# A change to a kernel

A Trainium2 kernel in raw Bass. Each change is traced through the code before it is run; then its result is given, and at the end why.

## The inputs

From the reference program:

~~~python
kernel_name = 'mk_lm_tower_d1_tok_ids512_r4_60e75c'
~~~

The reference program's inputs, by name, type and shape:

~~~text
x: int32 [32, 128]
L0_tok_token_emb: float32 [128, 128]
L0_tok_time_lin_w: float32 [64]
L0_tok_time_lin_b: float32 [64]
L0_tok_time_w: float32 [64]
L0_tok_time_b: float32 [64]
L0_tok_vel_w1: float32 [64]
L0_tok_vel_b1: float32 [64]
L0_tok_vel_w2: float32 [128, 64]
L0_tok_vel_b2: float32 [128]
L0_tok_vel_ln_g: float32 [128]
L0_tok_vel_ln_b: float32 [128]
L0_tok_dur_lin_w: float32 [64]
L0_tok_dur_lin_b: float32 [64]
L0_tok_dur_w: float32 [64]
L0_tok_dur_b: float32 [64]
L0_attn_W_qkv: float32 [128, 384]
L0_attn_b_qkv: float32 [384]
L0_attn_W_proj: float32 [128, 128]
L0_attn_b_proj: float32 [128]
L0_ffn_Ws: float32 [128, 8]
L0_ffn_bs: float32 [8]
L0_ffn_W1: float32 [8, 128, 512]
L0_ffn_b1: float32 [8, 512]
L0_ffn_W2: float32 [8, 512, 128]
L0_ffn_b2: float32 [8, 128]
~~~

## The kernel

This version passes the check below. Parts that the changes do not touch are left out, as marked.

~~~python
from contextlib import ExitStack
import concourse.bass as bass
import numpy as np
from concourse import mybir
ALU = mybir.AluOpType
ACT = mybir.ActivationFunctionType
AX = mybir.AxisListType
F32 = mybir.dt.float32
I32 = mybir.dt.int32
U32 = mybir.dt.uint32
BF16 = mybir.dt.bfloat16
F16 = mybir.dt.float16
P = 128
D = 128
H = 8
DH = D // H
HALF = D // 2
E = 8
F = 512
FC = F // P
TOKENS = 32 * 128
# ... lines 22 to 24 left out
ROWS = VOCAB + 1
TILES = -(-ROWS // P)
LAST = ROWS - (TILES - 1) * P
QUARTER = 32
BIAS_ROWS = 2 * QUARTER + 1
PAIRS = TILES // 2
# ... lines 31 to 35 left out
STEPS = TILES + E - 1
WIDE = D + 2
JOBS = TOKENS // P
MM_JOBS = 20
DMA_JOBS = JOBS - MM_JOBS
MM_TOKENS = MM_JOBS * P
# ... lines 42 to 48 stand in the diff
PHASE_ROWS = 7
DATA_ROWS = 4
def vocabulary_rows():
# ... lines 52 to 71 left out
def build(nc, x_dma, x_mm, phases, vel, vel_scale, consts, token_emb, weights, rows, w1, w2, b2, out):
    rows_by_expert = nc.dram_tensor("rows_by_expert", [TILES * P, WIDE], F32)
    row_places = nc.dram_tensor("row_places", [P * TILES, 1], U32)
    table_rows = nc.dram_tensor("table_rows", [(TILES - 1) * P + LAST_OUT, D], F32)
# ... lines 76 to 83 stand in the diff
        def sb(name, shape, dt=F32):
            return ctx.enter_context(nc.sbuf_tensor(name, shape, dt))
        def sem(name):
            return ctx.enter_context(nc.semaphore(name))
# ... lines 88 to 102 left out
        rw = sb("rw", [BIAS_ROWS, 3 * D + D + E])
        rest = sb("rest", [BIAS_ROWS, 3 * D + E])
        part = sb("part", [BIAS_ROWS, 3 * D + E], BF16)
# ... lines 106 to 119 stand in the diff
        h = sb("h", [P, TILES, D])
        turns = sb("turns", [P, TILES, D])
        frac = sb("frac", [P, TILES, D])
# ... lines 123 to 127 left out
        rstd2 = sb("rstd2", [P, TILES, 1])
# ... lines 129 to 136 left out
        wide_rows = sb("wide_rows", [P, TILES, WIDE])
        h2, pmax = wide_rows[:, :, 0:D], wide_rows[:, :, D:D + 1]
        x2 = sb("x2", [P, TILES, D])
# ... lines 140 to 157 stand in the diff
        source = sb("source", [P, TILES, 1])
        source_int = sb("source_int", [P, TILES, 1], U32)
        last_source = sb("last_source", [3 * QUARTER, 1])
# ... lines 161 to 164 left out
        step_expert = sb("step_expert", [1, STEPS], I32)
        sort_pick = sb("sort_pick", [P, TILES, ROWS], BF16)
        acc = sb("acc", [P, TILES, WIDE])
        acc_rows = acc[:, :, 0:D]
        acc_high = acc.rearrange("p t n -> p (t n)").bitcast(BF16).rearrange("p (t n two) -> p t n two", two=2, n=WIDE)[:, :, 0:D, 1]
        row_id = acc[:, :, D + 1:]
        hit = sb("hit", [P, STEPS, TILES])
        step_weight = sb("step_weight", [P, STEPS, 1])
        xT = sb("xT", [P, TILES, P])
        act_hid = sb("act_hid", [P, 2, FC, P])
# ... lines 175 to 181 stand in the diff
        tok_tile = sb("tok_tile", [P, DMA_JOBS])
        tok = sb("tok", [P, DMA_JOBS], U32)
# ... lines 184 to 189 left out
        ps = ctx.enter_context(nc.psum_tensor("ps", [P, 8, 512], F32))
        ps_phase = [ps[:, g, :].rearrange("p (t n) -> p t n", t=2)[:, :, 0:D + HALF] for g in range(PAIRS)]
        ps_vel = ps[:, 4, 0:P]
        ps_zv = [ps[:, g, :].rearrange("p (t k n) -> p t k n", t=2, k=2) for g in range(PAIRS)]
        ps_o = [ps[:, g, 0:2 * P].rearrange("p (t n) -> p t n", n=P) for g in range(PAIRS)]
        ps_turn = [ps[:, PAIRS + g, 0:2 * P].rearrange("p (t n) -> p t n", n=P) for g in range(PAIRS)]
        ps_gate_wb = ps[:, 6, 256:256 + 2 * E].rearrange("p (k e) -> p k e", e=E)
# ... lines 197 to 212 stand in the diff
        vel_out = sem("vel_out")
        frac_done = sem("frac_done")
# ... lines 215 to 219 left out
        x1_done = sem("x1_done")
# ... lines 221 to 239 left out
        x2_done = sem("x2_done")
# ... lines 241 to 246 left out
        lshift_done = sem("lshift_done")
        lexp_done = sem("lexp_done")
        onehot_done = sem("onehot_done")
        upper_done = sem("upper_done")
        less_done = sem("less_done")
        pmax_done = sem("pmax_done")
# ... lines 253 to 257 left out
        gelu_done = sem("gelu_done")
        down_done = sem("down_done")
        y_read = sem("y_read")
        tab_done = sem("tab_done")
# ... lines 262 to 265 left out
        x2_rest_done = sem("x2_rest_done")
        x2_high_done = sem("x2_high_done")
        x2_mid_done = sem("x2_mid_done")
        x2_low_done = sem("x2_low_done")
# ... lines 270 to 272 left out
        steps_done = sem("steps_done")
        source_cast = sem("source_cast")
        places_out = sem("places_out")
        tail_zeroed = sem("tail_zeroed")
        sort_ps = sem("sort_ps")
        acc_in = sem("acc_in")
        last_ids = sem("last_ids")
        high_done = sem("high_done")
        rest_done = sem("rest_done")
        mid_done = sem("mid_done")
        low_done = sem("low_done")
        table_out = sem("table_out")
        tok_places = sem("tok_places")
        DMA_PARTS = ((0, 4), (4, 8), (8, DMA_JOBS - 1), (DMA_JOBS - 1, DMA_JOBS))
        rows_got = [sem(f"rows_got{i}") for i in range(len(DMA_PARTS))]
        out_done = sem("out_done")
        ctx.enter_context(nc.allow_low_precision("sums of small whole numbers are exact"))
        def last_rows(t):
            return P if t < TILES - 1 else LAST
        block = ctx.enter_context(nc.Block())
        @block.sync
        def _(sp):
            sp.dma_start(ph_in[:, :], phases[:, :]).then_inc(phases_in, 16)
            sp.dma_start(rw[:, :], rows[:, :]).then_inc(rw_in, 16)
            sp.dma_start(h[:, 0, :], token_emb[:, :]).then_inc(emb_in, 16)
            sp.dma_start(w[:, :], weights[:, :]).then_inc(w_in, 16)
            sp.dma_start(con[:, :, :], consts[:, :, :]).then_inc(con_in, 16)
# ... lines 300 to 321 stand in the diff
            for t in range(TILES):
                n = P if t < TILES - 1 else LAST_OUT
                sp.wait_ge(tab_done, t + 1)
                sp.dma_start(table_rows.ap()[t * P:t * P + n, :], acc[0:n, t, 0:D]).then_inc(table_out, 16)
            for c, (a, b) in enumerate(DMA_PARTS):
                sp.wait_ge(rows_got[c], (b - a) * 16)
                sp.dma_start(out[0:DMA_TOKENS, :].rearrange("(p j) n -> p j n", p=P)[:, a:b, :],
                             got[:, a:b, :]).then_inc(out_done, 16)
            sp.wait_ge(out_done, 16 * (len(DMA_PARTS) + MM_BANKS))
        @block.gpsimd
        def _(pool):
            seq = [0]
            def then(ins):
                seq[0] += 1
                ins.then_inc(pool_seq, 1)
# ... lines 337 to 345 stand in the diff
                      allow_small_or_imprecise_dtypes=True)
            pool.iota(wide_rows[:, :, D + 1], [[P, TILES]], base=0, channel_multiplier=1,
                      allow_small_or_imprecise_dtypes=True)
            pool.memset(last3[:, :], 0.0)
            pool.memset(x3_last[:, :], 0.0)
            pool.memset(last_source[:, :], -1.0)
            pool.memset(last_id[:, :], -1.0)
            pool.memset(xT[:, TILES - 1, :], 0.0)
# ... lines 354 to 359 stand in the diff
                pool.wait_ge(var_done, n_var[0])
                k = at.stop - at.start
                then(pool.tensor_scalar(ve[0:n, at, 0], m[0:n, at, 1], EPS, 0.0, ALU.add, ALU.add))
                pool.tensor_tensor(r[0:n, at, 0], ve[0:n, at, 0], neg_half[0:n, 0:k], ALU.pow).then_inc(rstd_done, 1)
            def residual(i, g):
                a = slice(2 * g, 2 * g + 2)
                pool.wait_ge(x1_done, i + 1)
                pool.tensor_tensor(hx[:, a, :], h[:, a, :], x1[:, a, :], ALU.add).then_inc(hx_done, 1)
            def pair_root(g, m, r):
                inverse_root(P, slice(2 * g, 2 * g + 2), m, r)
# ... lines 370 to 378 stand in the diff
            def split(i):
                g = PAIR_ORDER[i]
                a = slice(2 * g, 2 * g + 2)
                if i:
                    pool.wait_ge(x2_low_done, i)
# ... lines 384 to 390 stand in the diff
                                             x2_mid[0:LAST, TILES - 1, :], ALU.subtract)
                ins.then_inc(x2_low_done, 1)
            for i in range(PAIRS):
                split(i)
            pool.wait_ge(source_done, 1)
            pool.tensor_copy(source_int[:, :, :], source[:, :, :]).then_inc(source_cast, 1)
            pool.wait_ge(source_cast, 1)
            pool.wait_ge(pmax_done, 1)
            pool.wait_ge(h2_done, PAIRS)
            for t in range(TILES):
                n = last_rows(t)
                pool.indirect_dma_start(
                    out=rows_by_expert.ap()[:, :], out_offset=bass.IndirectOffsetOnAxis(ap=source_int[0:n, t, :], axis=0),
                    in_=wide_rows[0:n, t, :], in_offset=None).then_inc(rows_sorted, 16)
            pool.wait_ge(tok_done, 1)
            pool.wait_ge(places_out, 16)
            for j in range(DMA_JOBS):
# ... lines 408 to 413 stand in the diff
                for j in range(a, b):
                    pool.indirect_dma_start(
                        out=got[:, j, :], out_offset=None, in_=table_rows.ap()[:, :],
                        in_offset=bass.IndirectOffsetOnAxis(ap=tok_place[:, j:j + 1], axis=0)).then_inc(rows_got[c], 16)
        @block.scalar
        def _(act):
            act.dma_start(vel_in[:, :], vel[:, :]).then_inc(vel_loaded, 16)
            act.wait_ge(zeros_set, 1)
            act.activation(scratch[:, 0:1], zeros[0:1, 0:1], ACT.Gelu)
            act.wait_ge(vel_loaded, 16)
            act.activation(vel_hid[0:HALF, VEL_AT:VEL_AT + N_VEL], vel_n, ACT.Gelu,
                           bias=vel_b1, scale=vel_w1).then_inc(vel_hidden, 1)
            act.activation(scratch[:, 1:2], zeros[0:1, 0:1], ACT.Sin)
            def sines(i):
# ... lines 428 to 430 left out
                ins = act.activation(h[:, a:b, c:], frac[:, a:b, c:], ACT.Sin, scale=TWO_PI_BELOW)
                if c == HALF:
                    act.wait_ge(phases_done, i + 1)
                    ins = act.activation(h[:, a:b, 0:HALF], ps_phase[g][:, a - 2 * g:, D:], ACT.Copy)
                ins.then_inc(sines_done, 1)
# ... lines 436 to 439 left out
            act.activation(second[2 * QUARTER:, :], rest[2 * QUARTER:, :], ACT.Copy).then_inc(bias_second, 1)
            sines(1)
            act.activation(bias3[QUARTER:2 * QUARTER, :], rest[QUARTER:2 * QUARTER, :], ACT.Copy).then_inc(bias_done, 1)
            def x1T_copy(i, g):
                act.wait_ge(x1T_ps, i + 1)
                act.activation(x1T[:, 2 * g:2 * g + 2, :], ps_turn[g], ACT.Copy).then_inc(x1T_done, 1)
# ... lines 446 to 449 left out
            def attT_copy(i, g):
                act.wait_ge(attT_ps, i + 1)
                act.activation(attT[:, 2 * g:2 * g + 2, :], ps_turn[g], ACT.Copy).then_inc(attT_done, 1)
            def h2T_copy(i, g):
                act.wait_ge(h2T_ps, i + 1)
                act.activation(h2T[:, 2 * g:2 * g + 2, :], ps_turn[g], ACT.Copy).then_inc(h2T_done, 1)
            x1T_copy(0, PAIR_ORDER[0])
            sines(2)
            act.activation(scratch[:, 2:3], zeros[0:1, 0:1], ACT.Exp)
            for step, i in ((x1T_copy, 1), (exps, 0), (exps, 1), (x1T_copy, 2), (attT_copy, 0), (exps, 2),
# ... lines 460 to 496 stand in the diff
                act.activation(xT.rearrange("p t n -> p (t n)")[:, a:b], ps_sort[i], ACT.Copy).then_inc(xT_done, 1)
            def gelu(b):
                act.wait_ge(up_done, b + 1)
                if b >= 2:
# ... lines 501 to 527 stand in the diff
                    for k in range(3):
# ... lines 529 to 540 stand in the diff
                act.activation(made[:, a:b, :], ps[:, PICK_BANKS[c], :].rearrange("p (j n) -> p j n", n=D),
                               ACT.Copy).then_inc(made_done, 1)
# ... lines 543 to 546 left out
        def _(pe):
# ... lines 548 to 552 left out
            pe.wait_ge(phases_in, 16)
            pe.wait_ge(cols_scaled, 1)
            for g in PAIR_ORDER:
                a, b, c = SINE_TILES[g]
                for t in range(a, b):
                    mm = pe.matmul(ps_phase[g][:, t - 2 * g, c:], row_basis[:, (t - 1) * P:t * P], phase_cols[:, c:],
                                   start=True, stop=True)
                mm.then_inc(phases_done, 1)
# ... lines 561 to 563 left out
            pe.wait_ge(consts_set, 1)
            pe.wait_ge(bias_done, 2)
            def x1_turn(i, g):
                if i == 0:
                    pe.wait_ge(con_in, 16)
                pe.wait_ge(x1_done, i + 1)
                for t in range(2):
                    mm = pe.transpose(ps_turn[g][:, t, :], x1[:, 2 * g + t, :], ident)
                mm.then_inc(x1T_ps, 1)
                bias = b_zv.rearrange("p (t m) -> p t m", t=1)
                pe.matmul(ps_zv[g].rearrange("p t k n -> p t (k n)"), ones_bf[0:BIAS_ROWS, :],
                          bias.broadcast_to([BIAS_ROWS, 2, 2 * D]), start=True, stop=False, skip_group_check=True)
            def scores(i, g):
# ... lines 577 to 579 left out
                for t in range(2):
                    mm = pe.matmul(ps_zv[g][:, t, :, :].rearrange("p k n -> p (k n)"), x1T[:, 2 * g + t, :],
# ... lines 582 to 598 left out
            def h2_turn(i, g):
                keep_warm(1)
                pe.wait_ge(h2_done, i + 1)
                for t in range(2):
                    mm = pe.transpose(ps_turn[g][:, t, :], h2[:, 2 * g + t, :], ident)
                mm.then_inc(h2T_ps, 1)
            def gate(i, g):
# ... lines 606 to 608 left out
                for t in range(2 * g, 2 * g + 2):
                    mm = pe.matmul(ps_gate[:, t, :], h2T[:, t, :], gate_wb[:, 0, :], start=True, stop=True)
                if i == PAIRS - 1:
                    mm.then_inc(gate_done, 1)
            def idle(i, g):
                keep_warm((1, 4)[i])
            def gate_weights(i, g):
                pe.matmul(ps_gate_wb[:, 1, :], ones_bf[0:BIAS_ROWS, :], b_gate, start=True, stop=True)
                pe.wait_ge(w_in, 16)
# ... lines 618 to 625 left out
            pe.wait_ge(onehot_done, 1)
# ... lines 627 to 631 left out
            for s in range(1, TILES + 1):
                mm = pe.matmul(ps_rank[:, :, s:TILES + 1, :], ones_bf[:, :], both(onehot[:, 0:TILES + 1 - s, :],
                               TILES + 1 - s), start=False, stop=False, skip_group_check=True)
            pe.wait_ge(less_done, 1)
            for s in range(TILES):
                mm = pe.matmul(ps_rank[:, 1, :, :], ones_bf[:, :],
# ... lines 638 to 724 stand in the diff
        def _(dve):
            seq = [0]
            def then(ins):
                seq[0] += 1
                ins.then_inc(dve_seq, 1)
                dve.wait_ge(dve_seq, seq[0])
            def tick(ins):
                seq[0] += 1
                ins.then_inc(dve_seq, 1)
# ... lines 734 to 741 left out
            dve.wait_ge(phases_in, 16)
            dve.tensor_scalar(phase_cols[0:DATA_ROWS, 0:D], phase_cols[0:DATA_ROWS, 0:D], float(1 / (2 * np.pi)), None,
                              ALU.mult).then_inc(cols_scaled, 1)
            def fraction(i):
# ... lines 746 to 750 left out
                dve.tensor_tensor(frac[:, a:b, c:], phase, turns[:, a:b, c:], ALU.subtract).then_inc(frac_done, 1)
            def stat(src, m, g):
                for t in (2 * g, 2 * g + 1):
                    ins = dve.bn_stats(stats[:, t, :], src[:, t, :])
                then(ins)
                for t in (2 * g, 2 * g + 1):
                    ins = dve.bn_aggr(m[:, t, :], stats[:, t, :])
                ins.then_inc(var_done, 1)
            def norm(src, m, r, dst, done, g):
                for t in (2 * g, 2 * g + 1):
                    ins = dve.tensor_scalar(dst[:, t, :], src[:, t, :], m[:, t, 0:1], r[:, t, :],
# ... lines 762 to 819 left out
            dve.tensor_tensor(w[:, D:2 * D], w[:, 0:D], w[:, D:2 * D], ALU.subtract).then_inc(wz_done, 1)
# ... lines 821 to 834 left out
            dve.wait_ge(scale_in, 16)
# ... lines 836 to 840 left out
            dve.wait_ge(con_in, 16)
            dve.tensor_scalar(center[:, :], ident, -1 / D, None, ALU.add).then_inc(center_done, 1)
            def gate_copy(i, g):
                dve.wait_ge(gate_ready, 1)
                dve.tensor_copy(gate_wb[:, :, :], ps_gate_wb).then_inc(gate_copied, 1)
            for step, i in ((shift, 1), (norm1, 2), (weigh, 0), (share, 0), (weigh, 1), (shift, 2), (share, 1),
                            (gate_copy, 0), (weigh, 2), (share, 2),
# ... lines 848 to 877 stand in the diff
            counted = tick(dve.tensor_tensor(past[:, :, :],
                                             row_no.rearrange("p (t e) -> p t e", e=1).broadcast_to(grid),
                                             ps_rank[:, 1, TILES:, 0:E - 1].broadcast_to(grid), ALU.is_ge))
            after(placed)
            dve.tensor_reduce(source[:, :, :], place[:, :, :], AX.X, ALU.add).then_inc(source_done, 1)
# ... lines 883 to 888 stand in the diff
                else:
                    dve.wait_ge(last_sources, 1)
                    ins = dve.tensor_scalar(sort_pick[0:3 * QUARTER, t, a:b], place_no[0:3 * QUARTER, a:b],
                                            last_source[:, :], None, ALU.is_equal)
                ins.then_inc(sort_picks, 1)
# ... lines 894 to 900 left out
            counted = tick(dve.tensor_reduce(step_tile[:, :, :], begun[:, :, :], AX.X, ALU.add))
            sort_picking(SORT_ORDER[2], 0, SORT_EARLY)
            after(counted)
            dve.tensor_tensor(step_expert[:, :], step_less_tile[0:1, :, 0], step_tile[:, :, 0], ALU.subtract
# ... lines 905 to 912 stand in the diff
            then(dve.tensor_scalar(tok_tile[:, :], tok_tile[:, :], ROUND, ROUND, ALU.add, ALU.subtract))
            then(dve.tensor_scalar(tok_row[:, :], tok_row[:, :], float(TILES), None, ALU.mult))
# ... lines 915 to 923 stand in the diff
            def step_weights():
                grid = [P, STEPS, TILES]
                dve.wait_ge(acc_in, 16)
                then(dve.tensor_tensor(hit[:, :, :], step_less_tile[:, :, :],
                                       sorted_expert.rearrange("p t a -> p a t").broadcast_to(grid), ALU.is_equal))
                then(dve.tensor_tensor(hit[:, :, :], hit[:, :, :],
# ... lines 930 to 939 stand in the diff
                if b < E:
# ... lines 941 to 947 stand in the diff
                    weighed[0] = tick(ins)
                else:
                    ins.then_inc(tab_done, 1)
            def rest_and_low(t):
                n = last_rows(t)
                dve.wait_ge(tab_done, t + 1)
# ... lines 954 to 982 stand in the diff
                                          ALU.mult, ALU.add))
            dve.wait_ge(down_done, STEPS)
            dve.scalar_tensor_tensor(acc[:, t, 0:D], ps_y[b % 2], step_weight[:, b, :], acc[:, t, 0:D],
                                     ALU.mult, ALU.add).then_inc(tab_done, 1)
            rest_and_low(t)
            for t in range(TILES):
                picking(t, FIRST_TOKENS, MM_TOKENS)
def kernel(**inputs):
    import numpy as _np
    import concourse.bacc as _bacc
# ... lines 993 to 1012 left out
    w1 = _np.zeros((P, E, F + FC), f32)
# ... lines 1014 to 1033 left out
    for name in arrays:
        arrays[name] = _np.ascontiguousarray(arrays[name])
        args.append(nc.dram_tensor(name, arrays[name].shape, mybir.dt.from_np(arrays[name].dtype),
                                   kind="ExternalInput").ap())
    args.append(nc.dram_tensor("out", (TOKENS, D), F32, kind="ExternalOutput").ap())
# ... lines 1039 to 1041 left out
~~~

## The check

Each version is built for the chip and then run in the instruction-level simulator with its race detector on. The run must end, and the outputs must be finite and agree with the reference within bounds. A version can fail by a data race, a semaphore race, a deadlock, NaN or inf, wrong values, a read of memory that it has not written, or a refusal by the build. The simulator fills memory that was never written with NaN and refuses most reads of bytes that still belong to an earlier tile.

## Change 1, to the kernel above

~~~diff
--- before.py
+++ after.py
@@ -42,7 +42,7 @@
 DMA_TOKENS = DMA_JOBS * P
 MM_BANK = 4
 MM_BANKS = MM_JOBS // MM_BANK
-FIRST_TOKENS = 2 * MM_BANK * P
+FIRST_TOKENS = MM_BANK * P
 LAST_OUT = QUARTER
 TWO_PI_BELOW = 6.283185
 ROUND = 1.5 * 2.0 ** 23
@@ -76,8 +76,9 @@
     SORT_ORDER = (0, 1, 4, 2, 3, 5)
     SORT_PARTS = ((0, P), (P, 2 * P), (2 * P, 4 * P), (4 * P, ROWS))
     SORT_EARLY = 2 * P
-    WEIGHED = {5: (0, 3), 6: (3, 6), 7: (6, 8)}
+    WEIGHED = {5: (0, 2), 6: (2, 5), 7: (5, 8)}
     WEIGHED.update((b, (b, b + 1)) for b in range(8, STEPS - 1))
+    STAGED = {0: (4, 5), 2: (6, 7, 8), 3: (9, 10, 11)}
     SINE_TILES = ((1, 2, HALF), (2, 4, 0), (4, 6, HALF))
     PAIR_ORDER = (0, 2, 1)
     with ExitStack() as ctx:
@@ -106,14 +107,17 @@
         second = sb("second", [BIAS_ROWS, 3 * D + E], BF16)
         bias3 = sb("bias3", [BIAS_ROWS, 3 * D + E], BF16)
         b_zv, b_proj, b_gate = bias3[:, 0:2 * D], bias3[:, 2 * D:3 * D], bias3[:, 3 * D:]
-        w1_now = sb("w1_now", [P, STEPS, F + FC])
+        w1_sb = sb("w1_sb", [P, E, F + FC])
+        w1_now = sb("w1_now", [P, STEPS - 2, F + FC])
+        w1_step = [w1_sb[:, 0, :]] + [w1_now[:, k, :] for k in range(STEPS - 2)] + [w1_sb[:, E - 1, :]]
         w2_sb = sb("w2_sb", [P, E, FC, D])
         b2_sb = sb("b2_sb", [P, E, D])
         zeros = sb("zeros", [P, 4 * P + 4], BF16)
         ones_bf = sb("ones_bf", [P, P], BF16)
         upper_bf = sb("upper_bf", [P, P], BF16)
         neg_half = sb("neg_half", [P, 2])
-        tie_rank = sb("tie_rank", [P, E])
+        tie_rank = sb("tie_rank", [P, TILES, E])
+        tie_less = sb("tie_less", [P, TILES, E])
         row_no = sb("row_no", [P, TILES])
         place_no = sb("place_no", [P, ROWS], F16)
         step_less_tile = sb("step_less_tile", [P, STEPS, TILES])
@@ -140,18 +144,15 @@
         x2_high = x2.rearrange("p t d -> p (t d)").bitcast(BF16).rearrange("p (t d two) -> p t d two", two=2, d=D)[:, :, :, 1]
         x2_rest = sb("x2_rest", [P, TILES, D])
         x2_mid = x2_rest.rearrange("p t d -> p (t d)").bitcast(BF16).rearrange("p (t d two) -> p t d two", two=2, d=D)[:, :, :, 1]
-        x3 = sb("x3", [P, 3, TILES, D], BF16)
+        x2_low = sb("x2_low", [P, TILES, D], BF16)
         x3_last = sb("x3_last", [3 * QUARTER, D], BF16)
         h2T = sb("h2T", [P, TILES, P])
         center = sb("center", [P, P])
         gate_wb = sb("gate_wb", [P, 2, E])
-        logits = sb("logits", [P, TILES, E])
         lmax = sb("lmax", [P, TILES, 1])
         lshift = sb("lshift", [P, TILES, E])
         lexp = sb("lexp", [P, TILES, E])
         lsum = sb("lsum", [P, TILES, 1])
-        best = sb("best", [P, TILES, E])
-        omax = sb("omax", [P, TILES, 1])
         onehot = sb("onehot", [P, TILES, E], BF16)
         less = sb("less", [P, TILES, E], BF16)
         place = sb("place", [P, TILES, E])
@@ -175,7 +176,7 @@
         y = sb("y", [P, STEPS, D])
         tab_rest = sb("tab_rest", [P, TILES, D])
         tab_mid = tab_rest.rearrange("p t d -> p (t d)").bitcast(BF16).rearrange("p (t d two) -> p t d two", two=2, d=D)[:, :, :, 1]
-        tab3 = sb("tab3", [P, TILES - 1, 3, D], BF16)
+        tab_low = sb("tab_low", [P, TILES - 1, D], BF16)
         last3 = sb("last3", [3 * QUARTER, D], BF16)
         last_id = sb("last_id", [3 * QUARTER, 1])
         tok_row = sb("tok_row", [P, DMA_JOBS])
@@ -197,16 +198,20 @@
         ps_gate = ps[:, 6, 0:TILES * E].rearrange("p (t e) -> p t e", e=E)
         ps_rank = ps[:, 6, 64:64 + 2 * (TILES + 1) * E].rearrange("p (k t e) -> p k t e", k=2, e=E)
         ps_idle = ps[:, 7, :]
+        logits = ps[:, 0, 256:256 + TILES * E].rearrange("p (t e) -> p t e", e=E)
+        best = ps[:, 0, 320:320 + TILES * (E + 1)].rearrange("p (t e) -> p t e", e=E + 1)
+        omax = ps[:, 0, 384:384 + TILES].rearrange("p (t e) -> p t e", e=1)
         ps_sort = [ps[:, bank, 0:b - a] for bank, (a, b) in zip((0, 1, 6, 7), SORT_PARTS)]
         ps_hid = [ps[:, i, :].rearrange("p (c n) -> p c n", n=P) for i in (2, 3)]
         ps_y = [ps[:, i, 0:P] for i in (4, 5)]
         PICK_BANKS = (0, 1, 6, 7, 2)
-        phases_in, vel_loaded, scale_in, con_in, emb_in, w_in, rw_in, w2_in, b2_in, tok_loaded, mm_loaded = (
+        phases_in, vel_loaded, scale_in, con_in, emb_in, w_in, rw_in, w1_in, w2_in, b2_in, tok_loaded, mm_loaded = (
             sem(n) for n in ("phases_in", "vel_loaded", "scale_in", "con_in", "emb_in", "w_in", "rw_in",
-                             "w2_in", "b2_in", "tok_loaded", "mm_loaded"))
-        w1_in = [sem(f"w1_in{k}") for k in range(STEPS)]
+                             "w1_in", "w2_in", "b2_in", "tok_loaded", "mm_loaded"))
+        w1_staged = sem("w1_staged")
         zeros_set = sem("zeros_set")
         consts_set = sem("consts_set")
+        ties_set = sem("ties_set")
         cols_scaled = sem("cols_scaled")
         phases_done = sem("phases_done")
         vel_hidden = sem("vel_hidden")
@@ -300,22 +305,15 @@
             sp.dma_start(vel_gb[:, :, :], vel_scale[:, :, :]).then_inc(scale_in, 16)
             sp.dma_start(tok_in[:, :], x_dma[:, :]).then_inc(tok_loaded, 16)
             sp.dma_start(mm_in[:, :], x_mm.broadcast_to([P, MM_TOKENS])).then_inc(mm_loaded, 16)
-            sp.dma_start(w1_now[:, 0, :], w1[:, 0, :]).then_inc(w1_in[0], 16)
+            sp.dma_start(w1_sb[:, :, :], w1[:, :, :]).then_inc(w1_in, 16)
             sp.dma_start(w2_sb[:, :, :, :], w2[:, :, :, :]).then_inc(w2_in, 16)
-            sp.dma_start(w1_now[:, STEPS - 1, :], w1[:, E - 1, :]).then_inc(w1_in[STEPS - 1], 16)
             sp.dma_start(b2_sb[:, :, :], b2.broadcast_to([P, E, D])).then_inc(b2_in, 16)
             sp.wait_ge(zeros_set, 1)
             sp.dma_start(rows_by_expert.ap()[ROWS:, :], zeros.bitcast(F32)[0:TILES * P - ROWS, 0:WIDE]
                          ).then_inc(tail_zeroed, 16)
-            sp.wait_ge(steps_done, 1)
-            for k in range(1, STEPS - 1):
-                e = sp.value_load(step_expert[0:1, k:k + 1], min_val=max(0, k - TILES + 1), max_val=min(k, E - 1))
-                sp.dma_start(w1_now[:, k, :], w1[:, bass.ds(e, 1), :].rearrange("p a n -> p (a n)")
-                             ).then_inc(w1_in[k], 16)
-                if k == 2:
-                    sp.wait_ge(source_cast, 1)
-                    sp.dma_start(row_places.rearrange("(p t) n -> p (t n)", p=P),
-                                 source_int[:, :, 0]).then_inc(places_out, 16)
+            sp.wait_ge(source_cast, 1)
+            sp.dma_start(row_places.rearrange("(p t) n -> p (t n)", p=P),
+                         source_int[:, :, 0]).then_inc(places_out, 16)
             sp.wait_ge(tail_zeroed, 16)
             sp.wait_ge(rows_sorted, TILES * 16)
             sp.dma_start(acc[:, :, :], rows_by_expert.rearrange("(t p) n -> p t n", p=P)).then_inc(acc_in, 16)
@@ -337,9 +335,8 @@
                 pool.wait_ge(pool_seq, seq[0])
             pool.memset(neg_half[:, :], -0.5)
             pool.memset(ones_bf[:, :], 1.0)
-            pool.memset(onehot[:, TILES - 1, :], 0.0)
-            pool.memset(less[:, TILES - 1, :], 0.0)
-            pool.iota(tie_rank[:, :], [[-1, E]], base=E, channel_multiplier=0, allow_small_or_imprecise_dtypes=True)
+            pool.memset(tie_rank[:, TILES - 1, :], 0.0)
+            pool.memset(tie_less[:, TILES - 1, :], float(2 * E))
             pool.iota(place_no[:, :], [[1, ROWS]], base=0, channel_multiplier=0,
                       allow_small_or_imprecise_dtypes=True)
             pool.iota(step_less_tile[:, :, :], [[1, STEPS], [-1, TILES]], base=0, channel_multiplier=0,
@@ -354,6 +351,11 @@
             pool.iota(row_no[:, :], [[P, TILES]], base=0, channel_multiplier=1,
                       allow_small_or_imprecise_dtypes=True).then_inc(consts_set, 1)
             pool.wait_ge(consts_set, 1)
+            for tie in (tie_rank, tie_less):
+                for a, b, n in ((0, TILES - 1, P), (TILES - 1, TILES, LAST)):
+                    ins = pool.iota(tie[0:n, a:b, :], [[0, b - a], [-1, E]], base=E, channel_multiplier=0,
+                                    allow_small_or_imprecise_dtypes=True)
+                ins.then_inc(ties_set, 1)
             n_var = [0]
             def inverse_root(n, at, m, r):
                 n_var[0] += 1
@@ -370,9 +372,10 @@
             pair_root(PAIR_ORDER[0], mv, rstd)
             pair_root(PAIR_ORDER[1], mv, rstd)
             inverse_root(HALF, slice(TILES, TILES + 1), mv, rstd)
+            pool.wait_ge(x1_done, 2)
             residual(0, PAIR_ORDER[0])
+            residual(1, PAIR_ORDER[1])
             pair_root(PAIR_ORDER[2], mv, rstd)
-            residual(1, PAIR_ORDER[1])
             residual(2, PAIR_ORDER[2])
             for g in PAIR_ORDER:
                 pair_root(g, mv2, rstd2)
@@ -384,7 +387,7 @@
                 pool.wait_ge(x2_done, i + 1)
                 pool.tensor_tensor(x2_rest[:, a, :], x2[:, a, :], x2_high[:, a, :], ALU.subtract).then_inc(x2_rest_done, 1)
                 pool.wait_ge(x2_rest_done, i + 1)
-                ins = pool.tensor_tensor(x3[:, 2, a, :], x2_rest[:, a, :], x2_mid[:, a, :], ALU.subtract)
+                ins = pool.tensor_tensor(x2_low[:, a, :], x2_rest[:, a, :], x2_mid[:, a, :], ALU.subtract)
                 if g == PAIRS - 1:
                     then(ins)
                     ins = pool.tensor_tensor(x3_last[2 * QUARTER:2 * QUARTER + LAST, :], x2_rest[0:LAST, TILES - 1, :],
@@ -408,6 +411,14 @@
                 pool.indirect_dma_start(
                     out=tok_place[:, j:j + 1], out_offset=None, in_=row_places.ap()[:, :],
                     in_offset=bass.IndirectOffsetOnAxis(ap=tok[:, j:j + 1], axis=0)).then_inc(tok_places, 16)
+            for t in range(TILES - 1):
+                pool.wait_ge(tab_done, t + 1)
+                pool.tensor_tensor(tab_rest[:, t, :], acc_rows[:, t, :], acc_high[:, t, :], ALU.subtract
+                                   ).then_inc(rest_done, 1)
+                pool.wait_ge(rest_done, t + 1)
+                pool.tensor_tensor(tab_low[:, t, :], tab_rest[:, t, :], tab_mid[:, t, :], ALU.subtract
+                                   ).then_inc(low_done, 1)
+                pool.wait_ge(low_done, t + 1)
             pool.wait_ge(tok_places, DMA_JOBS * 16)
             pool.wait_ge(table_out, TILES * 16)
             for c, (a, b) in enumerate(DMA_PARTS):
@@ -460,37 +471,24 @@
                             (attT_copy, 1), (attT_copy, 2), (h2T_copy, 0), (h2T_copy, 1), (h2T_copy, 2)):
                 step(i, PAIR_ORDER[i])
             def x2_high_copy(i):
-                g = PAIR_ORDER[i]
-                a = slice(2 * g, 2 * g + 2)
                 act.wait_ge(x2_done, i + 1)
-                ins = act.activation(x3[:, 0, a, :], x2_high[:, a, :], ACT.Copy)
-                if g == PAIRS - 1:
-                    ins = act.activation(x3_last[0:LAST, :], x2_high[0:LAST, TILES - 1, :], ACT.Copy)
-                ins.then_inc(x2_high_done, 1)
+                act.activation(x3_last[0:LAST, :], x2_high[0:LAST, TILES - 1, :], ACT.Copy).then_inc(x2_high_done, 1)
             def x2_mid_copy(i):
-                g = PAIR_ORDER[i]
-                a = slice(2 * g, 2 * g + 2)
                 act.wait_ge(x2_rest_done, i + 1)
-                ins = act.activation(x3[:, 1, a, :], x2_mid[:, a, :], ACT.Copy)
-                if g == PAIRS - 1:
-                    ins = act.activation(x3_last[QUARTER:QUARTER + LAST, :], x2_mid[0:LAST, TILES - 1, :], ACT.Copy)
-                ins.then_inc(x2_mid_done, 1)
+                act.activation(x3_last[QUARTER:QUARTER + LAST, :], x2_mid[0:LAST, TILES - 1, :], ACT.Copy
+                               ).then_inc(x2_mid_done, 1)
             def last_places():
                 act.wait_ge(source_done, 1)
                 for k in range(3):
                     ins = act.activation(last_source[k * QUARTER:k * QUARTER + LAST, :], source[0:LAST, TILES - 1, :],
                                          ACT.Copy)
                 ins.then_inc(last_sources, 1)
-            x2_high_copy(0)
             x2_high_copy(1)
-            x2_mid_copy(0)
             act.wait_ge(lshift_done, 1)
             act.activation(lexp[:, :, :], lshift[:, :, :], ACT.Exp).then_inc(lexp_done, 1)
             act.activation(scratch[:, 3:4], zeros[0:1, 0:1], ACT.Gelu)
             x2_mid_copy(1)
-            x2_high_copy(2)
             last_places()
-            x2_mid_copy(2)
             def xT_copy(i):
                 a, b = SORT_PARTS[i]
                 act.wait_ge(sort_ps, i + 1)
@@ -501,27 +499,21 @@
                     act.wait_ge(down_done, b - 1)
                 for c in range(FC):
                     act.activation(act_hid[:, b % 2, c, :], ps_hid[b % 2][:, c, :], ACT.Gelu,
-                                   bias=w1_now[:, b, F + c:F + c + 1]).then_inc(gelu_done, 1)
+                                   bias=w1_step[b][:, F + c:F + c + 1]).then_inc(gelu_done, 1)
             def high(t):
                 act.wait_ge(tab_done, t + 1)
-                if t < TILES - 1:
-                    act.activation(tab3[:, t, 0, :], acc_high[:, t, :], ACT.Copy).then_inc(high_done, 1)
-                else:
-                    act.activation(last3[0:LAST, :], acc_high[0:LAST, t, :], ACT.Copy).then_inc(high_done, 1)
+                act.activation(last3[0:LAST, :], acc_high[0:LAST, t, :], ACT.Copy).then_inc(high_done, 1)
             def mid(t):
                 act.wait_ge(rest_done, t + 1)
-                if t < TILES - 1:
-                    act.activation(tab3[:, t, 1, :], tab_mid[:, t, :], ACT.Copy).then_inc(mid_done, 1)
-                else:
-                    act.activation(last3[QUARTER:QUARTER + LAST, :], tab_mid[0:LAST, t, :], ACT.Copy
-                                   ).then_inc(mid_done, 1)
+                act.activation(last3[QUARTER:QUARTER + LAST, :], tab_mid[0:LAST, t, :], ACT.Copy).then_inc(mid_done, 1)
             xT_copy(0)
             xT_copy(1)
             gelu(0)
+            gelu(1)
             xT_copy(2)
-            gelu(1)
+            gelu(2)
             xT_copy(3)
-            for b in range(2, STEPS):
+            for b in range(3, STEPS):
                 gelu(b)
                 if b == 7:
                     act.wait_ge(acc_in, 16)
@@ -529,12 +521,8 @@
                         ins = act.activation(last_id[k * QUARTER:k * QUARTER + LAST, :], row_id[0:LAST, TILES - 1, :],
                                              ACT.Copy)
                     ins.then_inc(last_ids, 1)
-                if b >= 9:
-                    high(b - 9)
-                    mid(b - 9)
-            for t in (TILES - 2, TILES - 1):
-                high(t)
-                mid(t)
+            high(TILES - 1)
+            mid(TILES - 1)
             for c in range(MM_BANKS):
                 a, b = c * MM_BANK, c * MM_BANK + MM_BANK
                 act.wait_ge(picked, c + 1)
@@ -638,87 +626,103 @@
                                less[:, s:s + 1, :].broadcast_to([P, TILES + 1, E]), start=False, stop=(s == TILES - 1),
                                skip_group_check=True)
             mm.then_inc(rank_done, 1)
-            def sort(i):
+            def sort(i, first=0, end=TILES):
                 a, b = SORT_PARTS[i]
                 early = b <= SORT_EARLY
                 if i == 2:
                     pe.wait_ge(steps_done, 1)
-                for j, t in enumerate(SORT_ORDER):
+                for j in range(first, end):
+                    t = SORT_ORDER[j]
                     last = t == TILES - 1
                     pe.wait_ge(sort_picks, j + 1 if early else TILES + j + 1)
                     if last:
+                        if i == 0:
+                            pe.wait_ge(x2_high_done, 1)
+                            pe.wait_ge(x2_mid_done, 1)
                         mm = pe.matmul(ps_sort[i], x3_last[:, :], sort_pick[0:3 * QUARTER, t, a:b],
                                        start=False, stop=True)
                     else:
-                        for k, done in enumerate((x2_high_done, x2_mid_done, x2_low_done)):
+                        for k, (rows_part, done) in enumerate(((x2_high, x2_done), (x2_mid, x2_rest_done),
+                                                               (x2_low, x2_low_done))):
                             if i == 0:
                                 pe.wait_ge(done, PAIR_ORDER.index(t // 2) + 1)
-                            mm = pe.matmul(ps_sort[i], x3[:, k, t, :], sort_pick[:, t, a:b],
+                            mm = pe.matmul(ps_sort[i], rows_part[:, t, :], sort_pick[:, t, a:b],
                                            start=(j == 0 and k == 0), stop=False)
-                mm.then_inc(sort_ps, 1)
-            experts = []
+                if end == TILES:
+                    mm.then_inc(sort_ps, 1)
+            experts = {0: 0, STEPS - 1: E - 1}
             def expert(b):
-                experts.append(pe.value_load(step_expert[0:1, b:b + 1], min_val=max(0, b - TILES + 1),
-                                             max_val=min(b, E - 1)))
-            SORTED = (1, 3, 3, 4)
+                experts[b] = pe.value_load(step_expert[0:1, b:b + 1], min_val=max(0, b - TILES + 1),
+                                           max_val=min(b, E - 1))
+            def one(b, number):
+                return slice(number, number + 1) if b in (0, STEPS - 1) else bass.ds(number, 1)
+            SORTED = (1, 2, 3, 3, 4)
             def up(b):
-                pe.wait_ge(w1_in[b], 16)
+                if b in (0, STEPS - 1):
+                    pe.wait_ge(w1_in, 16)
+                else:
+                    pe.wait_ge(w1_staged, b)
                 if b < len(SORTED):
                     pe.wait_ge(xT_done, SORTED[b])
                 if b >= 2:
                     pe.wait_ge(gelu_done, FC * (b - 1))
-                tile = b - experts[b]
                 for c in range(FC):
-                    mm = pe.matmul(ps_hid[b % 2][:, c, :], w1_now[:, b, c * P:(c + 1) * P],
-                                   xT[:, bass.ds(tile, 1), :], start=True, stop=True)
+                    mm = pe.matmul(ps_hid[b % 2][:, c, :], w1_step[b][:, c * P:(c + 1) * P],
+                                   xT[:, one(b, b - experts[b]), :], start=True, stop=True)
                 mm.then_inc(up_done, 1)
             def down(b):
                 if b >= 2:
                     pe.wait_ge(y_read, b - 1)
                 for c in range(FC):
                     pe.wait_ge(gelu_done, FC * b + c + 1)
-                    mm = pe.matmul(ps_y[b % 2], act_hid[:, b % 2, c, :], w2_sb[:, bass.ds(experts[b], 1), c, :],
+                    mm = pe.matmul(ps_y[b % 2], act_hid[:, b % 2, c, :], w2_sb[:, one(b, experts[b]), c, :],
                                    start=(c == 0), stop=(c == FC - 1))
                 mm.then_inc(down_done, 1)
             def picking(banks, t, first):
                 last = t == TILES - 1
                 pe.wait_ge(pick_done, t + 1 if first else TILES + t + 1)
                 for k in range(1 if last else 3):
-                    pe.wait_ge((high_done, mid_done, low_done)[k], t + 1)
+                    pe.wait_ge((tab_done, rest_done, low_done)[k], t + 1)
                     if last:
-                        pe.wait_ge(mid_done, TILES)
+                        pe.wait_ge(high_done, 1)
+                        pe.wait_ge(mid_done, 1)
                         pe.wait_ge(low_done, TILES)
+                    rows_part = (acc_high, tab_mid, tab_low)[k]
                     for c in banks:
                         for j in range(c * MM_BANK, c * MM_BANK + MM_BANK):
                             tokens = slice(j * P, (j + 1) * P)
                             mm = pe.matmul(ps[:, PICK_BANKS[c], (j % MM_BANK) * D:(j % MM_BANK + 1) * D],
                                            pick[0:3 * QUARTER, t, tokens] if last else pick[:, t, tokens],
-                                           last3[:, :] if last else tab3[:, t, k, :],
+                                           last3[:, :] if last else rows_part[:, t, :],
                                            start=(t == 0 and k == 0 and j % MM_BANK == 0),
                                            stop=last, skip_group_check=True)
                         if last:
                             mm.then_inc(picked, 1)
             keep_warm(4)
             sort(0)
-            sort(1)
+            sort(1, 0, 2)
+            up(0)
+            sort(1, 2)
+            pe.wait_ge(steps_done, 1)
+            expert(1)
+            up(1)
+            sort(2)
             pe.wait_ge(w2_in, 16)
-            pe.wait_ge(steps_done, 1)
-            expert(0)
-            expert(1)
-            up(0)
-            sort(2)
-            up(1)
             down(0)
+            expert(2)
+            up(2)
+            down(1)
             sort(3)
-            for b in range(2, STEPS):
-                expert(b)
+            for b in range(3, STEPS):
+                if b < STEPS - 1:
+                    expert(b)
                 up(b)
                 down(b - 1)
-            picking((0, 1), 0, True)
+            picking((0,), 0, True)
             down(STEPS - 1)
             for t in range(1, TILES):
-                picking((0, 1), t, True)
-            for c in range(2, MM_BANKS):
+                picking((0,), t, True)
+            for c in range(1, MM_BANKS):
                 for t in range(TILES):
                     picking((c,), t, False)
         @block.vector
@@ -848,30 +852,23 @@
                             (stat2, 0), (stat2, 1), (stat2, 2), (norm2, 0), (norm2, 1)):
                 step(i, PAIR_ORDER[i])
             dve.tensor_copy(upper_bf[:, :], upper).then_inc(upper_done, 1)
+            dve.memset(best[:, :, E:], 0.5)
             root_ready()
             dve.wait_ge(gate_done, 1)
-            then(dve.tensor_tensor(logits[:, :, :], ps_gate, rstd2[:, :, :].broadcast_to([P, TILES, E]), ALU.mult))
-            then(dve.tensor_tensor(logits[:, :, :], logits[:, :, :],
-                                   gate_wb[:, 1:2, :].broadcast_to([P, TILES, E]), ALU.add))
-            then(dve.tensor_reduce(lmax[:, :, :], logits[:, :, :], AX.X, ALU.max))
+            then(dve.tensor_tensor(logits, ps_gate, rstd2[:, :, :].broadcast_to([P, TILES, E]), ALU.mult))
+            then(dve.tensor_tensor(logits, logits, gate_wb[:, 1:2, :].broadcast_to([P, TILES, E]), ALU.add))
+            then(dve.tensor_reduce(lmax[:, :, :], logits, AX.X, ALU.max))
             wide_max = lmax[:, :, :].broadcast_to([P, TILES, E])
-            then(dve.tensor_tensor(best[:, :, :], logits[:, :, :], wide_max, ALU.is_equal))
-            dve.tensor_tensor(lshift[:, :, :], logits[:, :, :], wide_max, ALU.subtract).then_inc(lshift_done, 1)
-            dve.wait_ge(consts_set, 1)
-            then(dve.tensor_tensor(best[:, :, :], best[:, :, :],
-                                   tie_rank.rearrange("p (a e) -> p a e", a=1).broadcast_to([P, TILES, E]), ALU.mult))
-            then(dve.tensor_reduce(omax[:, :, :], best[:, :, :], AX.X, ALU.max))
-            for dst, src, op, done in ((onehot, best, ALU.is_equal, onehot_done),
-                                       (less, tie_rank.rearrange("p (a e) -> p a e", a=1).broadcast_to([P, TILES, E]),
-                                        ALU.is_lt, less_done)):
-                for a, b, n in ((0, TILES - 1, P), (TILES - 1, TILES, LAST)):
-                    ins = dve.tensor_tensor(dst[0:n, a:b, :], src[0:n, a:b, :],
-                                            omax[0:n, a:b, :].broadcast_to([n, b - a, E]), op)
-                ins.then_inc(done, 1)
+            then(dve.tensor_tensor(best[:, :, 0:E], logits, wide_max, ALU.is_equal))
+            dve.tensor_tensor(lshift[:, :, :], logits, wide_max, ALU.subtract).then_inc(lshift_done, 1)
+            dve.wait_ge(ties_set, 2)
+            then(dve.tensor_tensor(best[:, :, 0:E], best[:, :, 0:E], tie_rank[:, :, :], ALU.mult))
+            then(dve.tensor_reduce(omax, best, AX.X, ALU.max))
+            dve.tensor_tensor(onehot[:, :, :], best[:, :, 0:E], omax.broadcast_to([P, TILES, E]), ALU.is_equal
+                              ).then_inc(onehot_done, 1)
+            dve.tensor_tensor(less[:, :, :], tie_less[:, :, :], omax.broadcast_to([P, TILES, E]), ALU.is_lt
+                              ).then_inc(less_done, 1)
             norm(h2, mv2, rstd2, x2, x2_done, PAIR_ORDER[2])
-            dve.wait_ge(lexp_done, 1)
-            then(dve.tensor_reduce(lsum[:, :, :], lexp[:, :, :], AX.X, ALU.add))
-            dve.reciprocal(pmax[:, :, :], lsum[:, :, :]).then_inc(pmax_done, 1)
             dve.wait_ge(rank_done, 1)
             placed = tick(dve.tensor_tensor(place[:, :, :], ps_rank[:, 1, 0:TILES, :], onehot[:, :, :], ALU.mult))
             grid = [P, TILES, E - 1]
@@ -883,6 +880,8 @@
             after(counted)
             counted = tick(dve.tensor_reduce(sorted_expert[:, :, :], past[:, :, :], AX.X, ALU.add))
             dve.wait_ge(source_done, 1)
+            def expert(b):
+                return dve.value_load(step_expert[0:1, b:b + 1], min_val=max(0, b - TILES + 1), max_val=min(b, E - 1))
             def sort_picking(t, a, b):
                 if t < TILES - 1:
                     ins = dve.tensor_scalar(sort_pick[:, t, a:b], place_no[:, a:b], source[:, t, :], None, ALU.is_equal)
@@ -905,8 +904,21 @@
                               ).then_inc(steps_done, 1)
             for t in SORT_ORDER[3:]:
                 sort_picking(t, 0, SORT_EARLY)
+            dve.wait_ge(lexp_done, 1)
+            then(dve.tensor_reduce(lsum[:, :, :], lexp[:, :, :], AX.X, ALU.add))
+            dve.reciprocal(pmax[:, :, :], lsum[:, :, :]).then_inc(pmax_done, 1)
+            dve.wait_ge(steps_done, 1)
+            dve.wait_ge(w1_in, 16)
+            def stage(k):
+                dve.tensor_copy(w1_step[k], w1_sb[:, bass.ds(experts[k], 1), :].rearrange("p a n -> p (a n)")
+                                ).then_inc(w1_staged, 1)
+            experts = {0: 0, 1: expert(1)}
+            stage(1)
             for t in SORT_ORDER:
                 sort_picking(t, SORT_EARLY, ROWS)
+            for k in (2, 3):
+                experts[k] = expert(k)
+                stage(k)
             dve.wait_ge(tok_loaded, 16)
             then(dve.tensor_scalar(tok_row[:, :], tok_in[:, :], float(VOCAB), 0.0, ALU.min, ALU.max))
             then(dve.tensor_scalar(tok_tile[:, :], tok_row[:, :], -(P - 1) / 2, 1 / P, ALU.add, ALU.mult))
@@ -915,9 +927,6 @@
             dve.scalar_tensor_tensor(tok[:, :], tok_tile[:, :], float(1 - P * TILES), tok_row[:, :],
                                      ALU.mult, ALU.add).then_inc(tok_done, 1)
             dve.wait_ge(b2_in, 16)
-            dve.wait_ge(steps_done, 1)
-            def expert(b):
-                return dve.value_load(step_expert[0:1, b:b + 1], min_val=max(0, b - TILES + 1), max_val=min(b, E - 1))
             def clip_tokens():
                 dve.wait_ge(mm_loaded, 16)
                 then(dve.tensor_scalar(mm_tok[:, :], mm_in[:, :], float(VOCAB), 0.0, ALU.min, ALU.max))
@@ -930,10 +939,12 @@
                                        acc[:, :, D:D + 1].rearrange("p t a -> p a t").broadcast_to(grid), ALU.mult))
                 then(dve.tensor_reduce(step_weight[:, :, :], hit[:, :, :], AX.X, ALU.add))
             weighed = [0]
+            def one(b, number):
+                return slice(number, number + 1) if b == 0 else bass.ds(number, 1)
             def add_bias(b):
                 dve.wait_ge(down_done, b + 1)
                 dve.tensor_tensor(y[:, b, :], ps_y[b % 2],
-                                  b2_sb[:, bass.ds(experts[b], 1), :].rearrange("p a n -> p (a n)"),
+                                  b2_sb[:, one(b, experts[b]), :].rearrange("p a n -> p (a n)"),
                                   ALU.add).then_inc(y_read, 1)
             def weigh_step(b):
                 dve.wait_ge(y_read, b + 1)
@@ -941,7 +952,7 @@
                     after(weighed[0])
                 else:
                     dve.wait_ge(tab_done, b - E + 1)
-                tile = bass.ds(b - experts[b], 1)
+                tile = one(b, b - experts[b])
                 ins = dve.scalar_tensor_tensor(
                     acc[:, tile, 0:D], y[:, b:b + 1, :], step_weight[:, b, :], acc[:, tile, 0:D], ALU.mult, ALU.add)
                 if b < E - 1:
@@ -954,29 +965,28 @@
                 dve.tensor_tensor(tab_rest[0:n, t, :], acc_rows[0:n, t, :], acc_high[0:n, t, :], ALU.subtract
                                   ).then_inc(rest_done, 1)
                 dve.wait_ge(rest_done, t + 1)
-                dst = tab3[:, t, 2, :] if t < TILES - 1 else last3[2 * QUARTER:2 * QUARTER + n, :]
+                dst = tab_low[:, t, :] if t < TILES - 1 else last3[2 * QUARTER:2 * QUARTER + n, :]
                 dve.tensor_tensor(dst, tab_rest[0:n, t, :], tab_mid[0:n, t, :], ALU.subtract).then_inc(low_done, 1)
             def picking(t, a, b):
                 n, number = (P, row_id[:, t, :]) if t < TILES - 1 else (3 * QUARTER, last_id[:, :])
                 if t == TILES - 1:
                     dve.wait_ge(last_ids, 1)
                 dve.tensor_scalar(pick[0:n, t, a:b], mm_tok[0:n, a:b], number, None, ALU.is_equal).then_inc(pick_done, 1)
-            experts = [expert(b) for b in range(3)]
             for b in range(STEPS - 1):
-                if b + 3 < STEPS:
-                    experts.append(expert(b + 3))
                 add_bias(b)
+                for k in STAGED.get(b, ()):
+                    experts[k] = expert(k)
+                    stage(k)
                 if b == 1:
                     clip_tokens()
                 if b == 5:
                     step_weights()
                 for k in range(*WEIGHED.get(b, (0, 0))):
+                    if k == b and 6 <= b < 6 + TILES:
+                        picking(b - 6, 0, FIRST_TOKENS)
                     weigh_step(k)
-                if b >= 8:
-                    rest_and_low(b - 8)
-                if 6 <= b < 6 + TILES:
-                    picking(b - 6, 0, FIRST_TOKENS)
-            rest_and_low(TILES - 2)
+                    if 6 <= b <= 7 and k == WEIGHED[b][0]:
+                        picking(b - 6, 0, FIRST_TOKENS)
             t, b = TILES - 1, STEPS - 1
             dve.wait_ge(tab_done, TILES - 1)
             then(dve.scalar_tensor_tensor(acc[:, t, 0:D], b2_sb[:, E - 1, :], step_weight[:, b, :], acc[:, t, 0:D],
~~~

### Trace

1. Hunks in order.
- FIRST_TOKENS drops from 1024 to 512. WEIGHED is regrouped and STAGED is new.
- w1 loads whole into `w1_sb`. `w1_now` has STEPS-2 slots, and `w1_step` maps a step to its buffer.
- `tie_rank` grows to [P, TILES, E], `tie_less` is new, `x3` becomes `x2_low`, and `tab3` becomes `tab_low`.
- `logits`, `best` and `omax` move to PSUM bank 0, columns 256, 320 and 384 on. Semaphores `w1_in` (now single), `w1_staged` and `ties_set` change or appear.
- SP loses the dynamic w1 loads. Pool gains tie iotas, a moved residual, and rest/low work for tiles 0..TILES-2.
- ACT loses most high/mid copies and reorders its gelus. PE reads the strided halves directly and reorders sort/up/down.
- DVE changes gating, delays pmax, stages w1, and keeps `rest_and_low` only for the last tile.

2. Sizes. SORT_ORDER names six tiles, so TILES=6, PAIRS=3, STEPS=13, LAST at most 32. `w1_now` was 13*516*4=26832 bytes. Now `w1_sb` takes 16512 and `w1_now` 22704, so +12384. x3 gives back 3072, tab3 2560, and the gate buffers about 400. Net growth is under 7 KiB. The allocation lines for several buffers are left out, so no total can be formed.

3. w1 staging. Is each slot written before use? Step 0 and step 12 read `w1_sb` after `pe.wait_ge(w1_in, 16)`. Steps 1..11 are staged by DVE in order: 1, then 2 and 3, then 4,5 at b=0, 6,7,8 at b=2, 9,10,11 at b=3. That is 11 increments, and `up(b)` waits `w1_staged` at b. `up(4)` needs DVE to finish `add_bias(0)`, which waits `down_done` 1. PE issues `down(0)` before `up(2)`, so this does not cycle. `up(6)` needs `add_bias(2)`, hence down(2), issued after up(3). `up(9)` needs down(3), issued after up(4). Gelu biases read the same slots after `up_done`. Closed.

4. PE and ACT order. xT copies 0 and 1 precede gelu(0), gelu(1), copy 2, gelu(2), copy 3. SORTED=(1,2,3,3,4): up(0) needs copy 0, up(1) copy 1, up(2) copy 2. Step 2 can choose tile 2, which lies in part 2 (columns 256..511), and step 4 can choose tile 4 in part 3. `sort(2)` precedes `up(2)` and waits for later picks; DVE makes these after `stage(1)`, whose own waits are `steps_done` and w1. ACT gelu(1) precedes copy 2, and PE issues up(1) before sort(2). No cycle.

5. x2 split. sort(0) reads x2_high after x2_done, x2_mid after x2_rest_done, and x2_low after x2_low_done, each at PAIR_ORDER.index(t//2)+1. Tile 5 reads `x3_last`. Its high and mid parts have single increments from ACT i=1, which is pair 2. Its low part comes with x2_low_done 2, already waited for at t=4. Each of those counters has one producer. These lines hold.

6. Gate operands in PSUM. `logits` from ps_gate and rstd2 has one PSUM input. The bias add, is_equal, lshift and the tie_rank product each have one too. Then:
`dve.tensor_tensor(onehot[:, :, :], best[:, :, 0:E], omax.broadcast_to(...), ALU.is_equal)`
Both `best` and `omax` are views of `ps`, bank 0. The Trainium skill's PSUM page says a VectorE instruction may take at most one tensor input from PSUM, and a second reads as zeros with no error. On the chip, onehot would then mark entries whose best is 0, the non-maximal experts. Ranks and sources would be wrong. Whether the builder refuses this, or the simulator imitates it, is not shown. `less` takes tie_less from SBUF and is legal.

7. Bank 0 neighbours. Does PE or ACT touch bank 0 meanwhile? Gate and rank matmuls use bank 6, and the idle view is bank 7. sort(0) starts after sort_picks, which follow `source`, later on DVE than both omax reads. The earlier users of ps_zv[0] and ps_o[0] end before x2 statistics, though several of those lines are left out. The memset of best column E to 0.5 keeps empty rows from matching zero. Nothing new shows here.

8. Ties. Pool waits consts_set after its memsets, then runs the iotas, two `ties_set` increments; DVE waits 2. Rows 0..LAST-1 of tile 5 are overwritten and the rest keep 0 or 16. With omax at most 8, `16 < omax` is false. Good.

9. Table split. Pool for t=0..4 waits tab_done t+1, writes tab_rest and increments rest_done, waits `rest_done` t+1, writes tab_low and increments low_done, then waits low_done t+1. DVE performs t=5: it waits tab_done 6, writes tab_rest[5], increments the same `rest_done`, then waits for 6. Can DVE's increment precede Pool's fifth? DVE reaches it after `tab_done` 5, `down_done` 13 and its own last weighing. PE's down(12) follows only `picking((0,), 0, True)`, which waits low_done 1. That orders Pool's t=0 work before DVE, and nothing more.

10. Middle and last trips. Suppose Pool has finished t=3, leaving rest_done at 4, and its t=4 subtraction is in flight or delayed. DVE sees tab_done 6 and its subtraction raises rest_done to 5. Pool's `pool.wait_ge(rest_done, 5)` is now met by DVE's increment while tab_rest[:, 4, :] may be unwritten. PE's wait for rest_done 5 before reading tab_mid[4] has the same defect. DVE's own wait for 6 counts all and is sound, as is ACT's mid(5). For low_done, DVE must see rest_done 6, but Pool's fifth low increment can still come after DVE's, so Pool's wait for 5 and PE's for t=4 are ambiguous as well. Pool's splits never wait for DVE's last tile, and DVE waits for none of Pool's splits of tiles 1 to 4 before its subtraction. Before the change DVE alone incremented both counters.

11. Remaining places. pmax is later but Pool waits `pmax_done` before the scatter; DVE needs acc_in only at b=5, so no loop. Pool's rest/low precedes its wait on table_out, and SP stores depend only on tab_done. Picks cover 512 columns for bank chunk 0, and the rest come in the last DVE loop. The `picking` counts are 6 and 12, matching.

12. Weighing. The shared `rest_done` and `low_done` counters give waits that different engines' increments can meet, which a race detector reports without depending on values. The two-PSUM-input comparison is a second fault. The page describes it as silent, so a refusal by the build is possible but less expected, and wrong values would appear only at the comparison. The forecast is a semaphore race first.

Verdict before the run: it fails with a semaphore race (chance of passing: 7 in 100).

### Result

The version was refused by the build.

~~~text
AssertionError: tensor_tensor: in0 and in1 cannot both be in PSUM; an instruction reads at most one non-scalar input from PSUM (copy one to SBUF first)
  line 1049, in kernel: build(nc, *args)
  line 728, in build: @block.vector
  line 867, in _: dve.tensor_tensor(onehot[:, :, :], best[:, :, 0:E], omax.broadcast_to([P, TILES, E]), ALU.is_equal
~~~

## Trying a fix

Step 6 found this fault: at line 867 `in0` is `best` and `in1` is `omax`, both views of `ps`; `omax` must live in SBUF. Also mended are step 10's shared counters and a duplicate `picking` of tile 1 at b=7.

~~~diff
--- before.py
+++ after.py
@@ -201,5 +201,5 @@
         logits = ps[:, 0, 256:256 + TILES * E].rearrange("p (t e) -> p t e", e=E)
         best = ps[:, 0, 320:320 + TILES * (E + 1)].rearrange("p (t e) -> p t e", e=E + 1)
-        omax = ps[:, 0, 384:384 + TILES].rearrange("p (t e) -> p t e", e=1)
+        omax = sb("omax", [P, TILES, 1])[:, :, :]
         ps_sort = [ps[:, bank, 0:b - a] for bank, (a, b) in zip((0, 1, 6, 7), SORT_PARTS)]
         ps_hid = [ps[:, i, :].rearrange("p (c n) -> p c n", n=P) for i in (2, 3)]
@@ -961,4 +961,5 @@
                     ins.then_inc(tab_done, 1)
             def rest_and_low(t):
+                dve.wait_ge(low_done, t)
                 n = last_rows(t)
                 dve.wait_ge(tab_done, t + 1)
@@ -983,5 +984,5 @@
                     step_weights()
                 for k in range(*WEIGHED.get(b, (0, 0))):
-                    if k == b and 6 <= b < 6 + TILES:
+                    if k == b and 8 <= b < 6 + TILES:
                         picking(b - 6, 0, FIRST_TOKENS)
                     weigh_step(k)
~~~

`omax` costs 24 bytes a partition and leaves one PSUM input. DVE's wait for `low_done` 5 puts its increments behind Pool's five, and Pool needs only `tab_done` 5 for them, so no cycle. At b=7 both k=5 and k=7 called `picking(1)`, making seven early increments and letting PE's wait for 7 pass too soon; now there are six. Left-out lines, the new order on bank 0 and value loads remain risks. Chance of passing: 80 in 100.

The patched version passed the check.

The patched version passed the simulator's check; it was not run on a chip. Moving `omax` to SBUF cures the refused line and keeps `best` in PSUM. The other two hunks had no run alone, so neither is proven. "Pool needs only `tab_done` 5" is too narrow: `pool.wait_ge(places_out, 16)` and `tok_done` come earlier. DVE's last split now cannot overlap Pool's fifth; separate last-tile counters would also do.

## Why change 1 failed

The deciding rule is the one in the message, and the Trainium skill's PSUM page states the same limit for VectorE: one tensor input from PSUM. A broadcast operand is still a tensor input, not a pointer scalar. Before change 1 both operands of the `onehot` comparison were `sb(...)` tensors, and that protected it.

On a chip. The build refuses this version, so no program exists and nothing reaches a chip.

The trace in hindsight. Step 6 found the exact instruction and rule. Step 12 then ranked it below the semaphore race, calling a build refusal "less expected". "Each version is built for the chip and then run" puts any refusal ahead of every simulator fault; whether the builder checks this was left unsettled.

Steps 9 and 10 stand by the code on the shared counters, though no run showed that race. In the patched version `dve.wait_ge(low_done, t)`, with t=5, puts DVE's increments of both counters behind Pool's.

Step 11 is false in "The `picking` counts are 6 and 12, matching". With `7: (5, 8)`, trip b=7 issues `picking(1, ...)` at k=5 by the second condition and again at k=7 by `k == b`. The totals are 7 and 13. In the first round PE's `tab_done` waits still order each tile's picks, but its wait for `pick_done` 7 is met by the first round's last pick, so PE could read tile 0's second-round picks before they exist (no run showed it). The patched version's `8 <= b < 6 + TILES` gives 6 and 12.

To carry over. When a change moves VectorE intermediates from SBUF into PSUM views, list in0 and in1 of every instruction that reads them, counting a broadcast operand as a tensor, and rank a clear operand-rule breach ahead of any fault that needs the simulator. Where two conditions in a loop can issue the same helper, count its calls trip by trip.
